# Graph network with edge messages, GCN layers and attention over nodes

A Trainium2 kernel in raw Bass, and a series of changes to it. Each change is traced through the code, then its result is given.

The kernel streams the edges in chunks of 125 x 22 through `BUFS` = 3 slots. SP loads edge features, gpsimd gathers source rows by indirect DMA, PE forms edge products, ACT applies functions and stores rows, and the vector engine runs a segmented scan over each chunk. Beside the first pass it builds an adjacency count matrix in float8, window by window. If the counts fit, the GCN layers become dense matmuls of adjacency blocks with tables split into float16 parts; otherwise they use the gather-and-scan pass. An attention layer keeps a running maximum per head. Named semaphores order every exchange between engines, and `do` makes the vector engine wait for the completion of the instruction passed to it.

## The inputs

The reference program's inputs, by name, type and shape:

~~~text
x: float32 [6250, 64]
src: int32 [206250]
dst: int32 [206250]
edge_attr_64: float32 [206250, 64]
L0_gnn_M_W: float32 [64, 128]
L0_gnn_M_b: float32 [64]
L0_gnn_U_W: float32 [64, 128]
L0_gnn_U_b: float32 [64]
L1_gnn_W1: float32 [64, 32]
L1_gnn_b1: float32 [32]
L1_gnn_W2: float32 [32, 64]
L1_gnn_b2: float32 [64]
L2_gnn_W_node: float32 [64, 64]
L2_gnn_W_edge: float32 [64, 64]
L2_gnn_attn_query: float32 [4, 16]
L2_gnn_attn_key: float32 [4, 16]
L2_gnn_attn_edge: float32 [4, 16]
L2_gnn_bias: float32 [64]
L3_gnn_W1: float32 [64, 64]
L3_gnn_b1: float32 [64]
L3_gnn_gamma1: float32 [64]
L3_gnn_beta1: float32 [64]
L3_gnn_W2: float32 [64, 64]
L3_gnn_b2: float32 [64]
L3_gnn_gamma2: float32 [64]
L3_gnn_beta2: float32 [64]
~~~

## The kernel

This version passes the check below. Parts that the changes do not touch are left out, as marked.

~~~python
import concourse.bass as bass
from concourse import mybir
from contextlib import ExitStack
F32 = mybir.dt.float32
BF16 = mybir.dt.bfloat16
F16 = mybir.dt.float16
F8 = mybir.dt.float8e4
I32 = mybir.dt.int32
ALU = mybir.AluOpType
ACT = mybir.ActivationFunctionType
AX = mybir.AxisListType.X
P = 125
D = 64
HEADS = 4
HD = D // HEADS
BIG = 1.0e30
GROUP = 3
BANK = 512
U = 22
BUFS = 3
PAIRS = U // 2
EPS = 1e-5
WIN = 5
STEP = 25
WIN_EDGES = 2 * P
WINS = P // WIN
PEAK = 16384.0
MAX_COUNT = 15
ABUFS = 5
HIST_CHUNKS = 21
FIRST_BLOCK = 24
FLAG_AT = 0.5
HC = 10
HSTEPS = 8
AW = HD + 1
ROW2 = HEADS * AW
def gnn_kernel(nc, a, out):
    N, E = a["x"].shape[0], a["src"].shape[0]
    B, J = N // P, E // P
    CHUNKS = J // U
    WGROUPS = N // (WIN * P)
    ITER = CHUNKS // BUFS
    ABLOCKS = CHUNKS - FIRST_BLOCK
# ... lines 44 to 46 left out
    with ctx:
        def sb(name, shape, dt=F32):
            return ctx.enter_context(nc.sbuf_tensor(name, shape, dt))
        sems = {}
        def S(name):
            if name not in sems:
                sems[name] = ctx.enter_context(nc.semaphore(name))
            return sems[name]
        def dram(name, shape):
            return nc.dram_tensor(name, shape, F32, kind="Internal").ap()
        adjacency = nc.dram_tensor("adjacency", [ABLOCKS, P, B * P // 2], BF16, kind="Internal").ap()
        SEGS = P // STEP
        WROWS = E // P * SEGS + 2 * SEGS
        FILLERS = (WROWS // SEGS + 1) * P - STEP - E
# ... lines 61 to 63 left out
        start_node = nc.dram_tensor("start_node", [N, 1], I32, kind="Internal").ap()
# ... lines 65 to 74 left out
        X = sb("X", [P, B, D])
# ... lines 76 to 96 left out
        WG = sb("WG", [128, 128])
        WE = sb("WE", [128, 2 * (D + HEADS)])
        WU = sb("WU", [128, D])
        WN = sb("WN", [128, 2 * (D + 2 * HEADS)])
# ... lines 101 to 148 left out
        XZ = big[:, 0:B * 2 * D].rearrange("p (b f) -> p b f", b=B)
        query = big[:, :].rearrange("p (j h) -> p j h", h=HEADS)
        dstI = Zflat[:, 0:J].bitcast(I32)
        JH = HIST_CHUNKS * HSTEPS * HC
# ... lines 153 to 155 left out
        RAW = 4 * P
# ... lines 157 to 164 left out
        junk = tmpf[:, 0:AB4].bitcast(F8)[:, 0:B * P].rearrange("p (b d) -> p b d", b=B)
        WK = WIN * B + P
        HOTS = 8
        winhot = [Tflat[:, n * WK:(n + 1) * WK].bitcast(BF16) for n in range(HOTS + 1)]
        assert BUFS * AB4 <= N and (HOTS + 1) * WK <= B * (D + 2 * HEADS) and WINS % HOTS == 1
        abuf_space = [values[:, 0:AB4], factor[:, 0:AB4], runs[:, 0:AB4], gath_all[:, 0:AB4], gath_all[:, AB4:2 * AB4]]
        abuf = [t.bitcast(F8)[:, 0:B * P].rearrange("p (b d) -> p b d", b=B) for t in abuf_space]
        def pairs_of_bytes(t):
            return t.bitcast(BF16)[:, 0:B * P // 2]
        PARTS = {D: 2, 32: 3}
        def parts(w):
            n = PARTS[w]
            return big[:, 0:B * n * w // 2].bitcast(F16).rearrange("p (b t f) -> p b t f", b=B, t=n)
        ps = ctx.enter_context(nc.psum_tensor("ps", [128, 8, BANK], F32))
        def v3(t, w, n=B):
            return t[:, 0:n * w].rearrange("p (b f) -> p b f", b=n)
        def chunk3(t, w):
            return t[:, 0:U * w].rearrange("p (j f) -> p j f", j=U)
        def run3(t, w):
            return t[:, 0:w * (U + 1)].rearrange("p (f j) -> p f j", f=w)
        def rowsof(r, i, k):
            v = sums[r].rearrange("(p j) f -> p j f", p=P)
            return v[:, bass.ds(i * (BUFS * U) + k * U, U), :]
        PASSW = (D, 32, 32, ROW2, D, D)
        GCN_NO = {1: 0, 2: 1, 4: 2, 5: 3}
        def seq(r):
            return GCN_NO[r] if r in GCN_NO else r // 3
        def PS(name, r):
            return S(name + "_gcn") if r in GCN_NO else S(name)
        CORRW = (D, 32, 32, ROW2 + HEADS + 1, D, D)
        def units(src, kind):
            if kind == "pair":
                return [src[:, 2 * u:2 * u + 2, :].rearrange("p b f -> p (b f)") for u in range(B // 2)]
            return [src[:, u, :] for u in range(B)]
        T64, T32, T72 = v3(Tflat, D), v3(Tflat, 32), v3(Tflat, D + 2 * HEADS)
        tmp64 = v3(tmpf, D)
        LINEARS = {
# ... lines 202 to 209 left out
        ORDER = list(LINEARS)
# ... lines 211 to 214 left out
        def groups(name):
            us = LINEARS[name][0]
            return [us[i:i + GROUP] for i in range(0, len(us), GROUP)]
        BIASES = ("L0_gnn_M_b", "L0_gnn_U_b", "L1_gnn_b1", "L1_gnn_b2", "L2_gnn_bias", "L3_gnn_b1", "L3_gnn_gamma1",
                  "L3_gnn_beta1", "L3_gnn_b2", "L3_gnn_gamma2", "L3_gnn_beta2")
        W_LOADS = 18 + 4 + len(BIASES)
        HALVES = (range(0, 6), range(6, PAIRS))
        SIDE = ((range(0, 3), range(3, 6), range(6, HSTEPS)), (range(0, 8), range(8, 16), range(16, WINS)))
        PAIRS_W = (WINS + 1) // 2
        def pair_bank(p):
            return 7 if p == PAIRS_W - 1 else 4 + p % 3
        block = ctx.enter_context(nc.Block())
        @block.sync
        def _(sp):
            dense = [None]
            def load(dst, src, sem="loaded"):
                sp.dma_start(dst, src).then_inc(S(sem), 16)
# ... lines 232 to 267 left out
            def store_table(r, src):
                sp.wait_ge(PS("table_ready", r), seq(r) + 1)
                sp.dma_start(tables[r].rearrange("(b p) f -> p b f", p=P), src).then_inc(PS("table", r), 16)
            def gcn_loads(r, src):
                with sp.If(dense[0] == 1):
                    sp.wait_ge(S("parts_ready"), seq(r) + 1)
                    with sp.Fori(0, B // ABUFS) as i:
                        for k in range(ABUFS):
                            sp.wait_ge(S("a_used"), i * ABUFS + (seq(r) * B + k + 1))
                            sp.dma_start(pairs_of_bytes(abuf_space[k]),
                                         adjacency[bass.ds(i * ABUFS + k, 1), :, :].rearrange("a p n -> (a p) n")).then_inc(S(f"a{k}"), 16)
                with sp.Else():
                    store_table(r, src)
# ... lines 281 to 286 left out
            def load_edges(i, k):
                sp.wait_ge(S("xt_turned"), (i * BUFS + k) * 2 + 2)
                sp.dma_start(chunk3(xe[k % BUFS], D), edges[:, bass.ds(i * (BUFS * U) + k * U, U), :]).then_inc(S(f"xe{k % BUFS}"), 16)
            with sp.Fori(0, HIST_CHUNKS // BUFS) as i:
                for k in range(BUFS):
# ... lines 292 to 308 left out
            gcn_loads(2, T32)
            sp.wait_ge(S("table_ready"), 2)
            sp.dma_start(tables[3].rearrange("(b p) f -> p b f", p=P), T72[:, :, 0:ROW2]).then_inc(S("table"), 16)
            sp.dma_start(query_table.rearrange("(b p) f -> p b f", p=P), T72[:, :, ROW2:ROW2 + HEADS]).then_inc(S("query_table"), 16)
            sp.wait_ge(S("query_put"), 16 * B)
            sp.dma_start(big[:, :], query_start[0:E, :].rearrange("(p j) h -> p (j h)", p=P)).then_inc(S("query_back"), 16)
            gcn_loads(4, T64)
            gcn_loads(5, T64)
# ... lines 317 to 320 left out
        def _(g):
# ... lines 322 to 336 left out
            g.affine_select(out=shift4[:, :], in_=shift4[:, :], compare_op=ALU.not_equal, fill=1.0, base=1 - WIN,
                            pattern=[[-1, P]], channel_multiplier=1).then_inc(S("pool_const"), 1)
            def gather(dst, table, index, sem):
                g.indirect_dma_start(out=dst, out_offset=None, in_=table,
                                     in_offset=bass.IndirectOffsetOnAxis(ap=index, axis=0)).then_inc(sem, 16)
            def edge_pass(r):
                w = PASSW[r]
                r0 = seq(r) * CHUNKS
                g.wait_ge(PS("table", r), 16 * (seq(r) + 1))
                for lo, hi in ((0, FIRST_BLOCK // BUFS), (FIRST_BLOCK // BUFS, ITER)) if r == 0 else ((0, ITER),):
                    if lo:
                        gather_windows()
                    gather_chunks(r, w, r0, lo, hi)
            def gather_chunks(r, w, r0, lo, hi):
                with g.Fori(lo, hi) as i:
                    for k in range(BUFS):
                        g.wait_ge(PS("idx_ready", r), i * BUFS + (r0 + k + 1))
                        g.sem_inc(S("gather_begun"), 1)
                        for j in range(U):
                            gather(chunk3(gath[k], w)[:, j, :], tables[r], idx[k][:, j:j + 1], PS(f"gathered{k}", r))
            def gather_windows():
                g.wait_ge(S("starts_back"), 16)
                g.tensor_scalar(winI[:, 1, :], winI[:, 0, :], SEGS, None, ALU.add).then_inc(S("win_index"), 1)
                g.wait_ge(S("win_index"), 1)
                g.wait_ge(S("wide_records"), 16 * SEGS)
                for n in range(WGROUPS):
                    for c in range(2):
                        gather(raw_flat[n][:, c * 2 * P:(c + 1) * 2 * P], wide_records, winI[:, c, n:n + 1], S("windows_gathered"))
            def node_gather(r):
                w = sums[r].shape[1]
                g.wait_ge(PS("stored", r), 16 * (CHUNKS * (seq(r) + 1) + 1))
                g.wait_ge(S("ends_ready"), 1)
                g.wait_ge(PS("z_free", r), seq(r) + 1)
                for b in range(B):
                    gather(v3(Zflat, w)[:, b, :], sums[r], endI[:, b:b + 1], PS("nodes_gathered", r))
            for r in range(6):
                if r == 3:
                    g.wait_ge(S("table_ready"), 2)
                    g.wait_ge(S("query_zero"), 32)
                    for b in range(B):
                        g.indirect_dma_start(out=query_start, out_offset=bass.IndirectOffsetOnAxis(ap=startI[:, b:b + 1], axis=0),
                                             in_=T72[:, b, ROW2:ROW2 + HEADS], in_offset=None).then_inc(S("query_put"), 16)
                    g.wait_ge(S("query_table"), 16)
                    gather(w0[:, :], query_table, firstI[:, 0:1], S("query_first"))
                if r in GCN_NO:
                    with g.If(dense == 0):
                        edge_pass(r)
# ... lines 384 to 394 left out
        def _(pe):
            def linear(name):
# ... lines 397 to 399 left out
                def turn(n):
                    q = base + n
                    if q >= 2:
                        pe.wait_ge(S("lin_copied"), q - 1)
                    for i, u in enumerate(gs[n]):
                        last = pe.transpose(ps[:, q % 2, i * P:(i + 1) * P], u, ident[0:P, 0:P])
                    last.then_inc(S("lin_turned"), 1)
                turn(0)
                for n in range(len(gs)):
# ... lines 409 to 414 left out
                    for i in range(len(gs[n])):
                        last = pe.matmul(ps[0:P, 2 + q % 2, i * ncol:(i + 1) * ncol], lin_in[q % 2][:, i, :], w[:, 0:ncol],
                                         start=True, stop=True)
                    last.then_inc(S("lin_done"), 1)
            def crossing(r, rhs):
                w = CORRW[r]
                per = min(8, BANK // w)
                pe.wait_ge(PS("cross_in", r), seq(r) + 1)
                for b in range(B):
                    last = pe.matmul(ps[0:P, b // per, (b % per) * w:(b % per + 1) * w], cross_sel[:, b * P:(b + 1) * P], rhs,
                                     start=True, stop=True)
                last.then_inc(PS("cross_out", r), 1)
            def gcn_products(r, rhs):
                w = PASSW[r]
                with pe.If(dense == 1):
                    pe.wait_ge(S("peak_in"), seq(r) + 1)
                    pe.matmul(ps[0:P, 7, 0:P], ones[:, :], tmpf[:, 0:P], start=True, stop=True).then_inc(S("peak_out"), 1)
                    pe.wait_ge(S("parts_ready"), seq(r) + 1)
                    with pe.Fori(0, B // ABUFS) as i:
                        for k in range(ABUFS):
                            pe.wait_ge(S(f"a{k}"), (i + (seq(r) * (B // ABUFS) + 1)) * 16)
                            pe.wait_ge(S("a_taken"), i * ABUFS + (seq(r) * B + k + 1))
                            pe.sem_inc(S("a_begun"), 1)
                            for b in range(B):
                                last = pe.matmul(ps[0:P, k, 0:PARTS[w] * w], abuf[k][:, b, :],
                                                 parts(w)[:, b, :, :].rearrange("p t f -> p (t f)"), start=(b == 0), stop=(b == B - 1))
                            last.then_inc(S("a_used"), 1)
                with pe.Else():
                    crossing(r, rhs)
            def column_sums(n):
                pe.wait_ge(S("colsum_in"), n + 1)
                pe.matmul(ps[0:P, 7, 0:D], ones[:, :], nt[:, 0, :], start=True, stop=True).then_inc(S("colsum_out"), 1)
            pe.wait_ge(S("loaded_w"), 16 * W_LOADS)
            pe.wait_ge(S("pool_const"), 12)
            pe.transpose(ps[:, 0, 0:128], srcG[:, :], ident[:, :])
# ... lines 450 to 457 left out
            def turn_edges(i, k, h):
                q = (i * BUFS + k) * 2 + h
                if h == 0:
                    pe.wait_ge(S(f"xe{k % BUFS}"), (i + k // BUFS) * 16 + 16)
                pe.wait_ge(S("xt_copied"), q + 1)
                for u in HALVES[h]:
                    v = u - HALVES[h][0]
                    last = pe.transpose(ps[:, v // 4, (v % 4) * P:(v % 4 + 1) * P], xe[k % BUFS][:, u * 2 * D:(u + 1) * 2 * D], ident[0:P, 0:P])
                last.then_inc(S("xt_turned"), 1)
            def edge_products(i, k, h):
                q = (i * BUFS + k) * 2 + h
                pe.wait_ge(S("xt_copied"), q + 2)
                pe.wait_ge(S("edge_taken"), q + 1)
                for u in HALVES[h]:
                    v = u - HALVES[h][0]
                    last = pe.matmul(ps[0:P, 2 + v // 3, (v % 3) * 136:(v % 3 + 1) * 136], xT[:, u, :], WE[:, :], start=True, stop=True)
                last.then_inc(S("edge_done"), 1)
            def hist(i, k, parts):
                for part in parts:
                    pe.wait_ge(S("hot_ready"), (i * BUFS + k) * HSTEPS + (part + 1))
                    for j in range(HC):
                        last = pe.matmul(ps[0:P, 7, 0:B], hotP[part % 2][:, j, :], hotB[part % 2][:, j, :], start=False, stop=False, skip_group_check=True)
                    last.then_inc(S("hot_used"), 1)
            def windows(i, k, ws):
                for w in ws:
                    at = (i * BUFS - (FIRST_BLOCK - k)) * WINS + w
                    pair = (i * BUFS - (FIRST_BLOCK - k)) * PAIRS_W + w // 2
                    pe.wait_ge(S("winhot"), at + 1)
                    if w % 2 == 0:
                        pe.wait_ge(S("win_copied"), pair + 1)
                    bank = pair_bank(w // 2)
                    hb = winhot[HOTS if w == WINS - 1 else w % HOTS]
                    for c in range(2):
                        last = pe.matmul(ps[0:P, bank, WIN * B * (w % 2):WIN * B * (w % 2 + 1)],
                                         hb[:, 2 * WIN * B + c * P:2 * WIN * B + (c + 1) * P],
                                         hb[:, c * WIN * B:(c + 1) * WIN * B], start=(c == 0), stop=(c == 1))
                    last.then_inc(S("win_done"), 1)
            def no_side(i, k, part):
                pass
            def turn_windows():
                pe.wait_ge(S("windows_gathered"), 16 * 2 * WGROUPS)
                for n in range(WGROUPS):
                    if n >= 3:
                        pe.wait_ge(S("keys_taken"), n - 2)
                    for m in range(4):
                        last = pe.transpose(ps[0:P, 4 + n % 3, m * P:(m + 1) * P], raw[n][:, m // 2, :, m % 2], ident[0:P, 0:P])
                    last.then_inc(S("windows_turned"), 1)
            turn_edges(0, 0, 0)
            for lo, hi, side in ((0, HIST_CHUNKS // BUFS, hist), (HIST_CHUNKS // BUFS, FIRST_BLOCK // BUFS, no_side), (FIRST_BLOCK // BUFS, ITER, windows)):
# ... lines 507 to 523 left out
            pe.wait_ge(S("checks_in"), 1)
            pe.wait_ge(S("xt_copied"), 2 * CHUNKS + 2)
            pe.matmul(ps[0:P, 7, 256:257], ones[:, :], check_parts[0][:, 0:1], start=True, stop=True).then_inc(S("checks_out"), 1)
            pe.wait_ge(S("flag_ready"), 1)
# ... lines 528 to 536 left out
            for m in range(6):
                last = pe.matmul(ps[0:P, m // 4, (m % 4) * P:(m % 4 + 1) * P], ones[:, :], v3(tmpf, P, 6)[:, m, :],
                                 start=True, stop=True)
            last.then_inc(S("diag_out"), 1)
            crossing(3, bnd[:, :])
            gcn_products(4, chunk3(rows, D)[:, U - 1, :])
# ... lines 543 to 550 left out
        def _(act):
            def linear(name):
                base = group_base[name]
                for n, us in enumerate(groups(name)):
                    q = base + n
                    act.wait_ge(S("lin_turned"), q + 1)
                    if q >= 2:
                        act.wait_ge(S("lin_done"), q - 1)
                    w = len(us)
                    act.copy(lin_in[q % 2][:, 0:w, :], ps[:, q % 2, 0:w * P].rearrange("p (u n) -> p u n", u=w)).then_inc(S("lin_copied"), 1)
            root_n = [0]
            def root(w=B):
                root_n[0] += 1
                act.wait_ge(S("root_in"), root_n[0])
                act.activation(rs_out[:, 0:w], rs_in[:, 0:w], ACT.Sqrt).then_inc(S("root_out"), 1)
            def expand(r, c, w):
                act.wait_ge(PS("keepc_ready", r), c + (seq(r) * CHUNKS + 1))
                act.copy(run3(factor, w)[:, :, 1:U + 1],
                         keepc[:, :].unsqueeze(1).to_broadcast([P, w, U])).then_inc(PS("factor_ready", r), 1)
            def store_rows(r, i, k, w):
# ... lines 571 to 579 left out
                act.copy(v[:, :, 0:w], run3(runs, w)[:, :, 1:U + 1].rearrange("p f j -> p j f")).then_inc(PS("rows_ready", r), 1)
                act.wait_ge(PS("rows_ready", r), c + (seq(r) * CHUNKS + 2))
                act.dma_start(rowsof(r, i, k), v).then_inc(PS("stored", r), 16)
            for suffix in ("", "_gcn"):
# ... lines 584 to 590 left out
            def copy_turned(i, k, h):
                q = (i * BUFS + k) * 2 + h
                act.wait_ge(S("xt_turned"), q + (2 * BUFS + 1))
                act.wait_ge(S("edge_done"), q + 1)
                n, at = len(HALVES[h]), HALVES[h][0]
                act.copy(xT[:, at:at + 4, :], ps[:, 0, 0:4 * P].rearrange("p (u n) -> p u n", n=P))
                act.copy(xT[:, at + 4:at + n, :], ps[:, 1, 0:(n - 4) * P].rearrange("p (u n) -> p u n", n=P)).then_inc(S("xt_copied"), 1)
            def relu(i, k):
                v = run3(values, D)[:, :, 1:U + 1]
                act.wait_ge(S("edge_taken"), (i * BUFS + k) * 2 + 3)
                act.activation(v, v, ACT.Relu).then_inc(S("messages_ready"), 1)
            def copy_windows(i, k, pairs):
                at = (i * BUFS - (FIRST_BLOCK - k)) * WINS
                if 0 in pairs:
                    act.wait_ge(S(f"block_stored{k}"), (i - (FIRST_BLOCK // BUFS - 1)) * 16)
                for p in pairs:
                    n = min(2, WINS - 2 * p)
                    act.wait_ge(S("win_done"), at + (2 * p + n + HOTS))
                    act.sem_inc(S("copy_begun"), 1)
                    act.copy(ablock[k][:, :, 2 * p * WIN:(2 * p + n) * WIN].rearrange("p b (w d) -> p w d b", w=n),
                             ps[0:P, pair_bank(p), 0:n * WIN * B].rearrange("p (w d b) -> p w d b", w=n, d=WIN),
                             saturate=False).then_inc(S("win_copied"), 1)
            def check_counts(i, k, part):
                pairs = WIN_PAIRS[part]
                lo, hi = pairs[0] * 2 * WIN, min((pairs[-1] + 1) * 2, WINS) * WIN
                act.wait_ge(S("win_copied"), (i * BUFS - (FIRST_BLOCK - k)) * PAIRS_W + (pairs[-1] + 1 + 3))
                act.sem_inc(S("copy_begun"), 1)
                return act.activation(junk[:, :, lo:hi], ablock[k][:, :, lo:hi], ACT.Relu, bias=check_bias,
                                      accum_out=check_parts[k][:, part:part + 1], saturate=False)
            WIN_PAIRS = (range(0, 4), range(4, 8), range(8, PAIRS_W))
# ... lines 621 to 691 left out
        def _(dve):
            done = [0]
            def do(ins):
                done[0] += 1
                ins.then_inc(S("dve"), 1)
                dve.wait_ge(S("dve"), done[0])
            def tell(name, n=1):
                dve.sem_inc(S(name), n)
            TT, TS, STT, CP = dve.tensor_tensor, dve.tensor_scalar, dve.scalar_tensor_tensor, dve.tensor_copy
            def over(t, w):
                return t.unsqueeze(2).to_broadcast([P, t.shape[1], w])
            def row(t, n):
                return t.unsqueeze(1).to_broadcast([P, n, t.shape[1]])
# ... lines 705 to 719 left out
            def divide(t, quotient, remainder, by, q, qI, rest, off):
                do(TS(qI, t, 1.0 / by, -0.5 + 0.5 / by, ALU.mult, ALU.add))
                do(CP(q, qI))
                do(STT(rest, q, -float(by), t, ALU.mult, ALU.add))
                do(TS(off, rest, 0.0, None, ALU.is_lt))
                do(TT(q, q, off, ALU.subtract))
                do(STT(rest, off, float(by), rest, ALU.mult, ALU.add))
                do(TS(off, rest, float(by), None, ALU.is_ge))
                do(TT(quotient, q, off, ALU.add))
                do(STT(remainder, off, -float(by), rest, ALU.mult, ALU.add))
# ... lines 730 to 759 left out
            def take(name, n, us, ins):
                dve.wait_ge(S("lin_done"), group_base[name] + n + 1)
                ins(n, us).then_inc(S("lin_taken"), 1)
                dve.wait_ge(S("lin_taken"), group_base[name] + n + 1)
            def product(name, op):
                ncol = LINEARS[name][2]
                per = 2 if len(LINEARS[name][0]) < B else 1
                for n, us in enumerate(groups(name)):
                    nb = len(us) * per
                    b0 = n * GROUP * per
                    v = ps[0:P, 2 + (group_base[name] + n) % 2, 0:len(us) * ncol].rearrange("p (b f) -> p b f", b=nb)
                    take(name, n, us, lambda n, us: op(v, b0, nb))
# ... lines 772 to 783 left out
            def layer_norm():
                m, v = nt[:, 0, 0:B], nt[:, 1, 0:B]
                do(dve.tensor_reduce(m, X[:, :, :], AX, ALU.add))
                do(TS(m, m, 1.0 / D, None, ALU.mult))
                do(TT(X[:, :, :], X[:, :, :], over(m, D), ALU.subtract))
                do(TT(tmp64, X[:, :, :], X[:, :, :], ALU.mult))
                do(dve.tensor_reduce(v, tmp64, AX, ALU.add))
                do(TS(v, v, 1.0 / D, EPS, ALU.mult, ALU.add))
                rsqrt(v)
                do(TT(X[:, :, :], X[:, :, :], over(v, D), ALU.mult))
            def copy_keep(r, i, k):
                TS(keepc[:, :], keep[:, bass.ds(i * (BUFS * U) + k * U, U)], 1.0, None, ALU.mult).then_inc(PS("keepc_ready", r), 1)
            def first_indices():
                for k in range(BUFS):
                    CP(idx[k][:, :], srcI[:, k * U:(k + 1) * U]).then_inc(S("idx_ready"), 1)
                dve.wait_ge(S("idx_ready"), BUFS)
            def next_indices(r, i, k):
                TS(idx[k][:, :], srcI[:, bass.ds(i * (BUFS * U) + (BUFS + k) * U, U)], 1, None, ALU.mult).then_inc(PS("idx_ready", r), 1)
            def scan(r, c, w):
                gc = c + (seq(r) * CHUNKS + 1)
                dve.wait_ge(PS("factor_ready", r), gc)
                dve.wait_ge(PS("rows_ready", r), gc)
                dve.wait_ge(PS("carried", r), gc)
                dve.tensor_tensor_scan(runs[:, 0:w * (U + 1)], factor[:, 0:w * (U + 1)], values[:, 0:w * (U + 1)], 0.0,
                                       ALU.mult, ALU.add).then_inc(PS("scanned", r), 1)
                dve.wait_ge(PS("scanned", r), gc)
                CP(run3(values, w)[:, :, 0:1], run3(runs, w)[:, :, U:U + 1]).then_inc(PS("carried", r), 1)
            def finish_sums(r):
                w, n0 = PASSW[r], seq(r) + 1
                dve.wait_ge(PS("rows_ready", r), n0 * CHUNKS + 1)
                dve.wait_ge(PS("carried", r), n0 * CHUNKS + 1)
                tell(("cross_in_gcn" if r in GCN_NO else "cross_in"))
                dve.wait_ge(PS("nodes_gathered", r), 16 * B * n0)
# ... lines 817 to 819 left out
                for n in range(0, B, 8):
                    m = min(8, B - n)
                    do(TT(z[:, n:n + m, :], z[:, n:n + m, :], ps[0:P, n // 8, 0:m * w].rearrange("p (b f) -> p b f", b=m), ALU.add))
                return z
            def gcn_sums(r, table):
                w, z, n0 = PASSW[r], v3(Zflat, PASSW[r]), seq(r)
                tell("z_free_gcn")
                before = done[0]
                with dve.If(dense[0] == 1):
                    t2, peak, scale, back = parts(w), nt[:, 0, 0:1], nt[:, 0, 1:2], nt[:, 0, 2:3]
                    do(dve.tensor_reduce(peak, table.rearrange("p b f -> p (b f)"), AX, ALU.max, apply_absolute_value=True))
                    do(TS(tmpf[:, 0:P], ident[0:P, 0:P], peak, None, ALU.mult))
                    tell("peak_in")
                    dve.wait_ge(S("peak_out"), n0 + 1)
                    do(dve.tensor_reduce(peak, ps[0:P, 7, 0:P], AX, ALU.max))
                    do(TS(back, peak, 1.0 / BIG, 1.0 / PEAK, ALU.max, ALU.mult))
                    do(dve.reciprocal(scale, back))
                    do(TS(t2[:, :, 0, :], table, scale, None, ALU.mult))
                    if PARTS[w] == 2:
                        do(STT(t2[:, :, 1, :], table, scale, t2[:, :, 0, :], ALU.mult, ALU.subtract))
                    else:
                        left = v3(tmpf, w)
                        do(STT(left, table, scale, t2[:, :, 0, :], ALU.mult, ALU.subtract))
                        do(CP(t2[:, :, 1, :], left))
                        do(TT(t2[:, :, 2, :], left, t2[:, :, 1, :], ALU.subtract))
                    tell("parts_ready")
                    with dve.Fori(0, B // ABUFS) as i:
                        for k in range(ABUFS):
                            n = i * ABUFS + (n0 * B + k)
                            dve.wait_ge(S("a_used"), n + (ABUFS + 1))
                            dve.wait_ge(S("z_summed"), n + 1)
                            part = rows[:, k * D:k * D + w]
                            dve.tensor_reduce(part, ps[0:P, k, 0:PARTS[w] * w].rearrange("p (t f) -> p f t", t=PARTS[w]), AX, ALU.add).then_inc(S("a_taken"), 1)
                            dve.wait_ge(S("a_taken"), n + (ABUFS + 1))
                            at = bass.ds(i * ABUFS + k, 1)
                            STT(z[:, at, :].rearrange("p a f -> p (a f)"), part, back, table[:, at, :].rearrange("p a f -> p (a f)"),
                                ALU.mult, ALU.add).then_inc(S("z_summed"), 1)
                    dve.wait_ge(S("z_summed"), (n0 + 1) * B + ABUFS)
                    dve.sem_inc(S("dve"), BRANCH - (done[0] - before))
                done[0] = before
                with dve.Else():
                    tell("table_ready_gcn")
                    do(dve.memset(values[:, :], 0.0))
                    do(dve.memset(factor[:, :], 0.0))
                    with dve.Fori(0, ITER) as i:
                        for k in range(BUFS):
                            c = i * BUFS + k
                            copy_keep(r, i, k)
                            dve.wait_ge(PS(f"gathered{k}", r), (i + (n0 * ITER + 1)) * (16 * U))
                            CP(run3(values, w)[:, :, 1:U + 1], chunk3(gath[k], w).rearrange("p j f -> p f j")).then_inc(PS("values_ready", r), 1)
                            dve.wait_ge(PS("values_ready", r), c + (n0 * CHUNKS + 1))
                            next_indices(r, i, k)
                            scan(r, c, w)
# ... lines 873 to 877 left out
            BRANCH = 32
# ... lines 879 to 895 left out
            def take_edges(i, k, h):
                q = (i * BUFS + k) * 2 + h
                cols = i * (BUFS * U) + k * U
                dve.wait_ge(S("edge_done"), q + 3)
                g3 = chunk3(gath[k], D)
                banks = [(2 + b, HALVES[h][0] * 2 + 6 * b, 2 * min(3, len(HALVES[h]) - 3 * b)) for b in range(2)]
                for bank, at, n in banks:
                    v = ps[0:P, bank, 0:n * 68].rearrange("p (j f) -> p j f", j=n)
                    TS(edge_logit[:, bass.ds(cols + at, n), :], v[:, :, D:D + HEADS], 1.0, None, ALU.mult)
                if h == 0:
                    dve.wait_ge(S(f"gathered{k}"), (i + 1) * (16 * U))
                for bank, at, n in banks:
                    v = ps[0:P, bank, 0:n * 68].rearrange("p (j f) -> p f j", j=n)
                    last = TT(run3(values, D)[:, :, 1 + at:1 + at + n], g3[:, at:at + n, :].rearrange("p j f -> p f j"), v[:, 0:D, :], ALU.add)
                last.then_inc(S("edge_taken"), 1)
            def hist(i, k, parts):
                for part in parts:
                    n = (i * BUFS + k) * HSTEPS + part
                    dve.wait_ge(S("hot_used"), n + 1)
                    at = bass.ds((i * BUFS + k) * (HSTEPS * HC) + part * HC, HC)
                    TT(hotP[part % 2], pnode[:, at].unsqueeze(2).to_broadcast([P, HC, P]),
                       iotaP[:, :].unsqueeze(1).to_broadcast([P, HC, P]), ALU.is_equal)
                    TT(hotB[part % 2], bnode[:, at].unsqueeze(2).to_broadcast([P, HC, B]),
                       iotaB[:, :].unsqueeze(1).to_broadcast([P, HC, B]), ALU.is_equal).then_inc(S("hot_ready"), 1)
            def take_keys():
                do(dve.memset(keys[:, N // WIN * 4:], -1.0))
                for n in range(WGROUPS):
                    dve.wait_ge(S("windows_turned"), n + 1)
                    turned = ps[0:P, 4 + n % 3, 0:4 * P].rearrange("p (c v w) -> p w c v", c=2, v=2)
                    k4 = keys[:, n * 4 * P:(n + 1) * 4 * P].rearrange("p (w c v) -> p w c v", c=2, v=2)
                    CP(k4[:, :, :, 1], turned[:, :, :, 1])
                    STT(k4[:, :, :, 0], turned[:, :, :, 0], -float(n * P * WIN * B), win_off[:, :].unsqueeze(2).to_broadcast([P, P, 2]),
                        ALU.add, ALU.subtract).then_inc(S("keys_taken"), 1)
                dve.wait_ge(S("keys_taken"), WGROUPS)
            def window_keys(i, k):
                n = i * BUFS - (FIRST_BLOCK - k)
                TS(keys_all[:, k % BUFS * (WINS * 4):(k % BUFS + 1) * (WINS * 4)], keys[:, bass.ds(n * (WINS * 4), WINS * 4)], 1.0, None, ALU.mult).then_inc(S("keys_ready"), 1)
            def windows(i, k, ws):
                for w in ws:
                    at = (i * BUFS - (FIRST_BLOCK - k)) * WINS + w
                    dve.wait_ge(S("win_done"), at + 1)
                    hb = winhot[HOTS if w == WINS - 1 else w % HOTS]
                    for c in range(2):
                        TS(hb[:, c * WIN * B:(c + 1) * WIN * B], iotaW[:, :], keys_of[k][:, w, 2 * c:2 * c + 1], None, ALU.is_equal)
                        last = TS(hb[:, 2 * WIN * B + c * P:2 * WIN * B + (c + 1) * P], iotaP[:, :], keys_of[k][:, w, 2 * c + 1:2 * c + 2], None, ALU.is_equal)
                    last.then_inc(S("winhot"), 1)
            def keep_checks(n, k):
                dve.wait_ge(S("checked"), n + 1)
                dve.wait_ge(S("check_kept"), n + 1)
                TT(check_max, check_max, check_parts[k], ALU.max).then_inc(S("check_kept"), 1)
            dve.wait_ge(S("hist_begun"), 1)
            def no_side(i, k, part):
                pass
            for lo, hi, side in ((0, HIST_CHUNKS // BUFS, hist), (HIST_CHUNKS // BUFS, FIRST_BLOCK // BUFS, no_side), (FIRST_BLOCK // BUFS, ITER, windows)):
# ... lines 950 to 952 left out
                with dve.Fori(lo, hi) as i:
                    for k in range(BUFS):
                        c = i * BUFS + k
                        steps = SIDE[side is windows]
                        if side is windows:
                            dve.wait_ge(S("keys_ready"), c - (FIRST_BLOCK - 1))
                        copy_keep(0, i, k)
                        side(i, k, steps[0])
                        take_edges(i, k, 0)
                        side(i, k, steps[1])
                        take_edges(i, k, 1)
                        side(i, k, steps[2][:1])
                        dve.wait_ge(S("edge_taken"), c * 2 + 3)
                        next_indices(0, i, k)
                        side(i, k, steps[2][1:])
                        if side is windows:
                            window_keys(i, k + 1)
                            keep_checks(c - FIRST_BLOCK, k - 1)
                        dve.wait_ge(S("messages_ready"), c + 1)
                        scan(0, c, D)
                if side is not hist:
                    continue
                dve.wait_ge(S("hot_used"), HIST_CHUNKS * HSTEPS + 2)
                do(CP(deg[:, :], ps[0:P, 7, 0:B]))
                tell("cum_in")
                dve.wait_ge(S("cum_out"), 1)
# ... lines 979 to 999 left out
                do(TS(before_block, node_no[:, :], float(E), None, ALU.add))
                do(TT(tot, tot, before_block, ALU.mult))
                do(TT(startI[:, :], first, tot, ALU.add))
                do(TS(dis[:, :], deg[:, :], 1.0, None, ALU.add))
                rsqrt(dis[:, :])
            tell("x_fixed")
            dve.wait_ge(S("win_copied"), ABLOCKS * PAIRS_W + 3)
            for k in range(BUFS):
                dve.wait_ge(S(f"block_stored{k}"), 16 * (ABLOCKS // BUFS + 1))
            dve.wait_ge(S("win_done"), ABLOCKS * WINS + HOTS)
            tell("spare_free")
            keep_checks(ABLOCKS, BUFS - 1)
            dve.wait_ge(S("check_kept"), ABLOCKS + 2)
            do(dve.tensor_reduce(check_parts[0][:, 0:1], check_max, AX, ALU.max))
            tell("checks_in")
            dve.wait_ge(S("checks_out"), 1)
            do(TS(flagI[:, :], ps[0:P, 7, 256:257], FLAG_AT, None, ALU.is_le))
            tell("flag_ready")
            dense[0] = dve.value_load(flagI[0:1, 0:1], min_val=0, max_val=1)
            dve.wait_ge(S("cross_iota"), 1)
            do(TS(cross_sel[:, :], cross_sel[:, :], edge_ends[:, 0:1], edge_ends[:, 2:3], ALU.is_equal, ALU.mult))
            finish_sums(0)
# ... lines 1022 to 1033 left out
            do(TT(z, z, row(bias[:, 2, 0:32], B), ALU.add))
            do(STT(T32, z, 0.0, over(dis[:, :], 32), ALU.max, ALU.mult))
            z = gcn_sums(2, T32)
            do(dve.memset(tmp64, 0.0))
            do(TT(tmp64[:, :, 0:32], z, over(dis[:, :], 32), ALU.mult))
            tell("in_gcn12")
            product("gcn12", lambda v, b0, nb: TT(X[:, b0:b0 + nb, :], X[:, b0:b0 + nb, :], v, ALU.add))
            do(TT(X[:, :, :], X[:, :, :], row(bias[:, 3, :], B), ALU.add))
            layer_norm()
            tell("in_attend")
            product("attend", lambda v, b0, nb: CP(T72[:, b0:b0 + nb, :], v))
            tell("table_ready")
            dve.wait_ge(S("query_back"), 16)
            dve.wait_ge(S("query_first"), 16)
            do(CP(query[:, 0, :], w0[:, :]))
            for h in range(HEADS):
                do(dve.tensor_tensor_scan(query[:, :, h], keep[:, :], query[:, :, h], 0.0, ALU.mult, ALU.add))
            do(TT(edge_logit[:, :, :], edge_logit[:, :, :], query, ALU.add))
            do(dve.memset(values[:, :], 0.0))
# ... lines 1053 to 1055 left out
            with dve.Fori(0, ITER) as i:
                for k in range(BUFS):
                    c = i * BUFS + k
                    n = [0]
                    def ldo(ins):
                        n[0] += 1
                        ins.then_inc(S("dve"), 1)
                        dve.wait_ge(S("dve"), c * STEPS + (loop_base + n[0]))
# ... lines 1064 to 1068 left out
                    ldo(TS(keepn[:, :], keep[:, cols], -1.0, BIG, ALU.add, ALU.mult))
                    dve.wait_ge(S("rows_ready"), c + (CHUNKS + 1))
                    for h in range(HEADS):
                        ldo(dve.tensor_tensor_scan(mrun[:, h, 1:U + 1], keepn[:, :], logitT[:, h, :], mrun[:, h, 0:1], ALU.add, ALU.max))
                    ldo(TT(expo[:, 0, :, :], mrun[:, :, 0:U], keepn[:, :].unsqueeze(1).to_broadcast([P, HEADS, U]), ALU.add))
                    ldo(TT(expo[:, 0, :, :], expo[:, 0, :, :], mrun[:, :, 1:U + 1], ALU.subtract))
                    TT(expo[:, 1, :, :], logitT[:, :, :], mrun[:, :, 1:U + 1], ALU.subtract).then_inc(S("expo_in"), 1)
                    dve.wait_ge(S("expo_in"), c + 1)
                    dve.wait_ge(S("expo_out"), c + 1)
# ... lines 1078 to 1084 left out
                            ins.then_inc(S("values_ready"), 1)
                            dve.wait_ge(S("values_ready"), c + 1)
                    ldo(CP(v4[:, :, HD, 1:U + 1], expo[:, 1, :, :]))
                    next_indices(3, i, k)
                    scan(3, c, ROW2)
                    dve.wait_ge(S("rows_ready"), c + (CHUNKS + 2))
                    ldo(CP(mrun[:, :, 0:1], mrun[:, :, U:U + 1]))
                    assert n[0] == STEPS
            done[0] = loop_base + CHUNKS * STEPS
            dve.wait_ge(S("carried"), 2 * CHUNKS + 1)
            last_row = chunk3(rows, ROW2 + HEADS)[:, U - 1, :]
            dm = v3(tmpf, P, 6)
            for m in range(6):
                col = last_row[:, ROW2 + m:ROW2 + m + 1] if m < HEADS else edge_ends[:, (0, 2)[m - HEADS]:(0, 2)[m - HEADS] + 1]
                do(TS(dm[:, m, :], ident[0:P, 0:P], col, None, ALU.mult))
            tell("diag_ready")
            dve.wait_ge(S("diag_out"), 1)
            same, t2 = dm[:, 0, :], dm[:, 1, :]
            do(TS(same, ps[0:P, 1, 0:P], edge_ends[:, 0:1], None, ALU.is_equal))
# ... lines 1104 to 1123 left out
            CW = CORRW[3]
# ... lines 1125 to 1183 left out
def kernel(**inputs):
# ... lines 1185 to 1189 left out
    for name, value in inputs.items():
        v = np.ascontiguousarray(value)
        arrays[name] = v
        args[name] = nc.dram_tensor(name, v.shape, mybir.dt.from_np(v.dtype), kind="ExternalInput").ap()
    out = nc.dram_tensor("out", inputs["x"].shape, F32, kind="ExternalOutput").ap()
# ... lines 1195 to 1198 left out
~~~

## The check

Each version is built for the chip and then run in the instruction-level simulator with its race detector on. The run must end, and the outputs must be finite and agree with the reference within bounds. A version can fail by a data race (a PSUM bank conflict among them), a semaphore race, a deadlock, NaN or inf, wrong values, a read of memory that it has not written, or a refusal by the build. The simulator fills memory that was never written with NaN and refuses most reads of bytes that still belong to an earlier tile.

## Change 1, to the kernel above

~~~diff
--- before.py
+++ after.py
@@ -171,10 +171,8 @@
         abuf = [t.bitcast(F8)[:, 0:B * P].rearrange("p (b d) -> p b d", b=B) for t in abuf_space]
         def pairs_of_bytes(t):
             return t.bitcast(BF16)[:, 0:B * P // 2]
-        PARTS = {D: 2, 32: 3}
-        def parts(w):
-            n = PARTS[w]
-            return big[:, 0:B * n * w // 2].bitcast(F16).rearrange("p (b t f) -> p b t f", b=B, t=n)
+        def parts2(w):
+            return big[:, 0:B * w].bitcast(F16).rearrange("p (b t f) -> p b t f", b=B, t=2)
         ps = ctx.enter_context(nc.psum_tensor("ps", [128, 8, BANK], F32))
         def v3(t, w, n=B):
             return t[:, 0:n * w].rearrange("p (b f) -> p b f", b=n)
@@ -371,7 +369,6 @@
                     gather(v3(Zflat, w)[:, b, :], sums[r], endI[:, b:b + 1], PS("nodes_gathered", r))
             for r in range(6):
                 if r == 3:
-                    g.wait_ge(S("table_ready"), 2)
                     g.wait_ge(S("query_zero"), 32)
                     for b in range(B):
                         g.indirect_dma_start(out=query_start, out_offset=bass.IndirectOffsetOnAxis(ap=startI[:, b:b + 1], axis=0),
@@ -436,8 +433,8 @@
                             pe.wait_ge(S("a_taken"), i * ABUFS + (seq(r) * B + k + 1))
                             pe.sem_inc(S("a_begun"), 1)
                             for b in range(B):
-                                last = pe.matmul(ps[0:P, k, 0:PARTS[w] * w], abuf[k][:, b, :],
-                                                 parts(w)[:, b, :, :].rearrange("p t f -> p (t f)"), start=(b == 0), stop=(b == B - 1))
+                                last = pe.matmul(ps[0:P, k, 0:2 * w], abuf[k][:, b, :],
+                                                 parts2(w)[:, b, :, :].rearrange("p t f -> p (t f)"), start=(b == 0), stop=(b == B - 1))
                             last.then_inc(S("a_used"), 1)
                 with pe.Else():
                     crossing(r, rhs)
@@ -826,7 +823,7 @@
                 tell("z_free_gcn")
                 before = done[0]
                 with dve.If(dense[0] == 1):
-                    t2, peak, scale, back = parts(w), nt[:, 0, 0:1], nt[:, 0, 1:2], nt[:, 0, 2:3]
+                    t2, peak, scale, back = parts2(w), nt[:, 0, 0:1], nt[:, 0, 1:2], nt[:, 0, 2:3]
                     do(dve.tensor_reduce(peak, table.rearrange("p b f -> p (b f)"), AX, ALU.max, apply_absolute_value=True))
                     do(TS(tmpf[:, 0:P], ident[0:P, 0:P], peak, None, ALU.mult))
                     tell("peak_in")
@@ -835,13 +832,7 @@
                     do(TS(back, peak, 1.0 / BIG, 1.0 / PEAK, ALU.max, ALU.mult))
                     do(dve.reciprocal(scale, back))
                     do(TS(t2[:, :, 0, :], table, scale, None, ALU.mult))
-                    if PARTS[w] == 2:
-                        do(STT(t2[:, :, 1, :], table, scale, t2[:, :, 0, :], ALU.mult, ALU.subtract))
-                    else:
-                        left = v3(tmpf, w)
-                        do(STT(left, table, scale, t2[:, :, 0, :], ALU.mult, ALU.subtract))
-                        do(CP(t2[:, :, 1, :], left))
-                        do(TT(t2[:, :, 2, :], left, t2[:, :, 1, :], ALU.subtract))
+                    do(STT(t2[:, :, 1, :], table, scale, t2[:, :, 0, :], ALU.mult, ALU.subtract))
                     tell("parts_ready")
                     with dve.Fori(0, B // ABUFS) as i:
                         for k in range(ABUFS):
@@ -849,7 +840,7 @@
                             dve.wait_ge(S("a_used"), n + (ABUFS + 1))
                             dve.wait_ge(S("z_summed"), n + 1)
                             part = rows[:, k * D:k * D + w]
-                            dve.tensor_reduce(part, ps[0:P, k, 0:PARTS[w] * w].rearrange("p (t f) -> p f t", t=PARTS[w]), AX, ALU.add).then_inc(S("a_taken"), 1)
+                            dve.tensor_reduce(part, ps[0:P, k, 0:2 * w].rearrange("p (t f) -> p f t", t=2), AX, ALU.add).then_inc(S("a_taken"), 1)
                             dve.wait_ge(S("a_taken"), n + (ABUFS + 1))
                             at = bass.ds(i * ABUFS + k, 1)
                             STT(z[:, at, :].rearrange("p a f -> p (a f)"), part, back, table[:, at, :].rearrange("p a f -> p (a f)"),
~~~

The change splits width-32 tables into two float16 parts instead of three and removes the gpsimd wait on `table_ready` before the `query_put` scatters. Two things are to be checked: whether two parts from `parts2` carry enough of the scaled table for the outputs to stay within bounds, and whether every scatter reads `T72` only after the `attend` product has written it.

`TS(t2[:, :, 0, :], table, scale, None, ALU.mult)` rounds the scaled table, peak 16384, to float16's 11 significant bits. The next `STT` stores the remainder, at most 2^-11 of the element, so about 2^-22 is lost. Split, matmuls and reduction all use 2*w = 64 columns. Two parts carry enough.

The scatters read `T72[:, b, ROW2:ROW2 + HEADS]`, columns 68 to 71 of 72. The vector engine fills them in the `attend` product, and the second `tell("table_ready")` follows. The Trainium skill's page "DMA: Bandwidth & Descriptors" puts every semaphore wait on the issuing sequencer. With the wait for 2 gone, gpsimd awaits only `query_zero` and can issue while the vector engine still has `gcn12`, `layer_norm()` and `attend` to run.

The other printed names on `Tflat` do not reach the last row's query words. `T64` ends at word 64*B. The nine `winhot` tiles end at 45*B + 1125, and the assert with an integer B (at least 42) leaves 9 or more words before 72*B. Row B - 1's four query words have no earlier write in the printed code, so its scatter reads uninitialized memory.

Verdict: it reads memory that it has not written, or goes out of bounds.

Result: the version read memory that it had not written, or went out of bounds.

~~~text
RuntimeError: Attempt to read data for sbuf tensor Tflat (id: 12) accessed memory that's uninitialized
~~~

## Change 2, to the kernel above

~~~diff
--- before.py
+++ after.py
@@ -171,10 +171,8 @@
         abuf = [t.bitcast(F8)[:, 0:B * P].rearrange("p (b d) -> p b d", b=B) for t in abuf_space]
         def pairs_of_bytes(t):
             return t.bitcast(BF16)[:, 0:B * P // 2]
-        PARTS = {D: 2, 32: 3}
-        def parts(w):
-            n = PARTS[w]
-            return big[:, 0:B * n * w // 2].bitcast(F16).rearrange("p (b t f) -> p b t f", b=B, t=n)
+        def parts2(w):
+            return big[:, 0:B * w].bitcast(F16).rearrange("p (b t f) -> p b t f", b=B, t=2)
         ps = ctx.enter_context(nc.psum_tensor("ps", [128, 8, BANK], F32))
         def v3(t, w, n=B):
             return t[:, 0:n * w].rearrange("p (b f) -> p b f", b=n)
@@ -436,8 +434,8 @@
                             pe.wait_ge(S("a_taken"), i * ABUFS + (seq(r) * B + k + 1))
                             pe.sem_inc(S("a_begun"), 1)
                             for b in range(B):
-                                last = pe.matmul(ps[0:P, k, 0:PARTS[w] * w], abuf[k][:, b, :],
-                                                 parts(w)[:, b, :, :].rearrange("p t f -> p (t f)"), start=(b == 0), stop=(b == B - 1))
+                                last = pe.matmul(ps[0:P, k, 0:2 * w], abuf[k][:, b, :],
+                                                 parts2(w)[:, b, :, :].rearrange("p t f -> p (t f)"), start=(b == 0), stop=(b == B - 1))
                             last.then_inc(S("a_used"), 1)
                 with pe.Else():
                     crossing(r, rhs)
@@ -826,7 +824,7 @@
                 tell("z_free_gcn")
                 before = done[0]
                 with dve.If(dense[0] == 1):
-                    t2, peak, scale, back = parts(w), nt[:, 0, 0:1], nt[:, 0, 1:2], nt[:, 0, 2:3]
+                    t2, peak, scale, back = parts2(w), nt[:, 0, 0:1], nt[:, 0, 1:2], nt[:, 0, 2:3]
                     do(dve.tensor_reduce(peak, table.rearrange("p b f -> p (b f)"), AX, ALU.max, apply_absolute_value=True))
                     do(TS(tmpf[:, 0:P], ident[0:P, 0:P], peak, None, ALU.mult))
                     tell("peak_in")
@@ -835,13 +833,7 @@
                     do(TS(back, peak, 1.0 / BIG, 1.0 / PEAK, ALU.max, ALU.mult))
                     do(dve.reciprocal(scale, back))
                     do(TS(t2[:, :, 0, :], table, scale, None, ALU.mult))
-                    if PARTS[w] == 2:
-                        do(STT(t2[:, :, 1, :], table, scale, t2[:, :, 0, :], ALU.mult, ALU.subtract))
-                    else:
-                        left = v3(tmpf, w)
-                        do(STT(left, table, scale, t2[:, :, 0, :], ALU.mult, ALU.subtract))
-                        do(CP(t2[:, :, 1, :], left))
-                        do(TT(t2[:, :, 2, :], left, t2[:, :, 1, :], ALU.subtract))
+                    do(STT(t2[:, :, 1, :], table, scale, t2[:, :, 0, :], ALU.mult, ALU.subtract))
                     tell("parts_ready")
                     with dve.Fori(0, B // ABUFS) as i:
                         for k in range(ABUFS):
@@ -849,7 +841,7 @@
                             dve.wait_ge(S("a_used"), n + (ABUFS + 1))
                             dve.wait_ge(S("z_summed"), n + 1)
                             part = rows[:, k * D:k * D + w]
-                            dve.tensor_reduce(part, ps[0:P, k, 0:PARTS[w] * w].rearrange("p (t f) -> p f t", t=PARTS[w]), AX, ALU.add).then_inc(S("a_taken"), 1)
+                            dve.tensor_reduce(part, ps[0:P, k, 0:2 * w].rearrange("p (t f) -> p f t", t=2), AX, ALU.add).then_inc(S("a_taken"), 1)
                             dve.wait_ge(S("a_taken"), n + (ABUFS + 1))
                             at = bass.ds(i * ABUFS + k, 1)
                             STT(z[:, at, :].rearrange("p a f -> p (a f)"), part, back, table[:, at, :].rearrange("p a f -> p (a f)"),
@@ -929,7 +921,7 @@
                 dve.wait_ge(S("keys_taken"), WGROUPS)
             def window_keys(i, k):
                 n = i * BUFS - (FIRST_BLOCK - k)
-                TS(keys_all[:, k % BUFS * (WINS * 4):(k % BUFS + 1) * (WINS * 4)], keys[:, bass.ds(n * (WINS * 4), WINS * 4)], 1.0, None, ALU.mult).then_inc(S("keys_ready"), 1)
+                TS(keys_of[k % BUFS][:, :, :].rearrange("p w c -> p (w c)"), keys[:, bass.ds(n * (WINS * 4), WINS * 4)], 1.0, None, ALU.mult).then_inc(S("keys_ready"), 1)
             def windows(i, k, ws):
                 for w in ws:
                     at = (i * BUFS - (FIRST_BLOCK - k)) * WINS + w
~~~

The change splits width-32 tables into two float16 parts instead of three and makes `window_keys` write through a flattened view of `keys_of` instead of a slice of `keys_all`. Two things are to be checked: whether two parts from `parts2` keep the width-32 products within bounds, and whether the flattened `keys_of[k % BUFS]` names exactly the elements that `windows` reads for that block.

`TS(t2[:, :, 0, :], table, scale, None, ALU.mult)` rounds the scaled table, peak 16384, to float16's 11 significant bits, and the `STT` after it stores the remainder, at most 2^-11 of the element, in 11 more. The loss is about 2^-22, the last bits of a float32. `big` supplies B*w words, which are B*2*w float16 values, and matmuls and reduction both use 64 columns at width 32. The products stay within bounds.

`windows` reads `keys_of[k][:, w, 2 * c:2 * c + 1]` and the column after it, for w from 0 to 24. `window_keys` now writes through the same views, which in the passing kernel must lie on the 100-word slice of `keys_all` that it filled: 25*4 = 100 elements, element w*4 + 2*c + v from element n*100 + w*4 + 2*c + v of `keys`, the `(w c v)` order of `take_keys`.

Entry (k + 1) % 3 was last read for block c - 2. The final window of block c has waited on `win_done`, which stands HOTS = 8 above the windows PE has finished; 17 of block c's are then done. Each needed its `winhot`, so the older reads are over. The `keys_ready` wait orders the new ones.

Verdict: it passes the check.

Result: the version passed the check.

## Change 3, to the kernel above

~~~diff
--- before.py
+++ after.py
@@ -849,7 +849,7 @@
                             dve.wait_ge(S("a_used"), n + (ABUFS + 1))
                             dve.wait_ge(S("z_summed"), n + 1)
                             part = rows[:, k * D:k * D + w]
-                            dve.tensor_reduce(part, ps[0:P, k, 0:PARTS[w] * w].rearrange("p (t f) -> p f t", t=PARTS[w]), AX, ALU.add).then_inc(S("a_taken"), 1)
+                            dve.tensor_reduce(part, ps[0:P, k, 0:2 * w].rearrange("p (t f) -> p f t", t=2), AX, ALU.add).then_inc(S("a_taken"), 1)
                             dve.wait_ge(S("a_taken"), n + (ABUFS + 1))
                             at = bass.ds(i * ABUFS + k, 1)
                             STT(z[:, at, :].rearrange("p a f -> p (a f)"), part, back, table[:, at, :].rearrange("p a f -> p (a f)"),
~~~

The change makes the reduction in `gcn_sums` read two column groups of `ps` at every width, while the split and the matmuls still follow `PARTS`. Two things are to be checked: whether the `"p (t f) -> p f t"` view with `t=2` lines up with the columns the matmuls write at both widths, and whether the sum of the groups read stays within bounds at width 32.

The matmuls write `ps[0:P, k, 0:PARTS[w] * w]` from `parts(w)` flattened by `"p t f -> p (t f)"`, so part t of feature f lands in column t*w + f. At width 64 that is 128 columns, and the reduction reads exactly 0:128. At width 32 it is 96 columns, and the reduction reads 0:64 as two groups of 32, columns f and 32 + f, which are parts 0 and 1 of the same feature. Every column read has been written, and the view lines up at both widths. `a_used` and `a_taken` still hand each bank over, and `start=(b == 0)` begins its next sum afresh, unread columns included.

Part 2 holds only what two float16 values leave behind. The first keeps 11 significant bits, its remainder is at most 2^-11 of the element, and rounding that remainder leaves about 2^-22. The adjacency entries are counts, none negative, so the dropped sum is about 2^-22 of the summed magnitudes, close to float32's own resolution. `back` rescales it with the rest, and the width-32 result stays within bounds.

Verdict: it passes the check.

Result: the version passed the check.
